# A change to a kernel

A Trainium2 kernel in Tile for eight cores. Each change is traced through the code before it is run; then its result is given, and at the end why.

## The reference

~~~python
import numpy as np
import jax
import jax.numpy as jnp
def _softmax(x, axis=-1):
    return jax.nn.softmax(x, axis=axis)
def _gelu(x):
    return jax.nn.gelu(x, approximate=True)
def _silu(x):
    return jax.nn.silu(x)
def _sigmoid(x):
    return jax.nn.sigmoid(x)
def _layernorm(x, axis=-1, eps=1e-05):
    m = jnp.mean(x, axis=axis, keepdims=True)
    v = jnp.var(x, axis=axis, keepdims=True)
    return (x - m) / jnp.sqrt(v + eps)
def _scatter_add(tgt, idx, src, axis=0):
    return tgt.at[idx].add(src)
def _segment_sum(src, seg, n):
    return jax.ops.segment_sum(src, seg, n)
kernel_name = 'mk_rec_standalone_d1_rec_r8_704400'
def setup_float32(seed: int=0):
    np.random.seed(seed)
    _w = jnp.asarray
    def _rec_inputs():
        import jax
        import jax.numpy as jnp
        _rk = jax.random.key(0)
        r_inputs = -0.00103678 + 1.00048 * jax.random.normal(jax.random.fold_in(_rk, 1), (512, 40, 16), jnp.float32)
        return r_inputs
    r_inputs = _rec_inputs()
    def _L0_rec_setup():
        import jax, jax.numpy as jnp
        import numpy as np
        B, M, D = (256, 40, 16)
        UNITS = [100, 100, 100]
        W_SCALE = 0.05
        key = jax.random.key(0)
        ks = jax.random.split(key, 6)
        inputs = jax.random.normal(ks[0], (B, M, D), dtype=jnp.float32)
        W0 = jax.random.normal(ks[1], (M, M, UNITS[0]), dtype=jnp.float32) * W_SCALE
        W1 = jax.random.normal(ks[2], (M, UNITS[0], UNITS[1]), dtype=jnp.float32) * W_SCALE
        W2 = jax.random.normal(ks[3], (M, UNITS[1], UNITS[2]), dtype=jnp.float32) * W_SCALE
        b0 = jnp.zeros((UNITS[0],), dtype=jnp.float32)
        b1 = jnp.zeros((UNITS[1],), dtype=jnp.float32)
        b2 = jnp.zeros((UNITS[2],), dtype=jnp.float32)
        lin_w = jax.random.normal(ks[4], (sum(UNITS), 1), dtype=jnp.float32) * W_SCALE
        lin_b = jnp.zeros((1,), dtype=jnp.float32)
        return {'inputs': inputs, 'W0': W0, 'W1': W1, 'W2': W2, 'b0': b0, 'b1': b1, 'b2': b2, 'lin_w': lin_w, 'lin_b': lin_b}
    _L0_rec_all = _L0_rec_setup()
    _L0_rec_in = {k: v for k, v in _L0_rec_all.items() if k in ('W0', 'W1', 'W2', 'b0', 'b1', 'b2', 'lin_w', 'lin_b')}
    del _L0_rec_all
    return {'r_inputs': r_inputs, 'L0_rec_W0': _L0_rec_in['W0'], 'L0_rec_W1': _L0_rec_in['W1'], 'L0_rec_W2': _L0_rec_in['W2'], 'L0_rec_b0': _L0_rec_in['b0'], 'L0_rec_b1': _L0_rec_in['b1'], 'L0_rec_b2': _L0_rec_in['b2'], 'L0_rec_lin_w': _L0_rec_in['lin_w'], 'L0_rec_lin_b': _L0_rec_in['lin_b']}
def reference_float32(r_inputs, L0_rec_W0, L0_rec_W1, L0_rec_W2, L0_rec_b0, L0_rec_b1, L0_rec_b2, L0_rec_lin_w, L0_rec_lin_b):
    import jax
    import jax.numpy as jnp
    def _L0_rec_ref(inputs, W0, W1, W2, b0, b1, b2, lin_w, lin_b):
        import jax, jax.numpy as jnp
        import numpy as np
        B, M, D = (256, 40, 16)
        UNITS = [100, 100, 100]
        W_SCALE = 0.05
        Ws = [W0, W1, W2]
        bs = [b0, b1, b2]
        base = inputs
        curr = base
        logit = []
        for Wk, bk in zip(Ws, bs):
            z = jnp.einsum('bid,bjd->bdij', base, curr)
            curr = jnp.einsum('bdij,ijh->bhd', z, Wk) + bk[None, :, None]
            logit.append(curr)
        pooled = jnp.sum(jnp.concatenate(logit, axis=1), axis=-1)
        out = pooled @ lin_w + lin_b
        return out
    y = _L0_rec_ref(r_inputs, L0_rec_W0, L0_rec_W1, L0_rec_W2, L0_rec_b0, L0_rec_b1, L0_rec_b2, L0_rec_lin_w, L0_rec_lin_b)
    return y
_drawn_inputs = setup_float32
def setup_float32(seed=0):
    import zlib
    import numpy as np
    out = dict(_drawn_inputs(seed))
    spreads = {'L0_rec_b0': (0.0, 0.1), 'L0_rec_b1': (0.0, 0.292), 'L0_rec_b2': (0.0, 0.294)}
    factors = {}
    for name, (base, spread) in spreads.items():
        noise = np.random.default_rng([zlib.crc32(name.encode()), seed]).standard_normal(out[name].shape)
        drawn = base * np.exp(spread * noise) if base else spread * noise
        out[name] = jnp.asarray(drawn.astype(out[name].dtype))
    for name, factor in factors.items():
        out[name] = (out[name] * factor).astype(out[name].dtype)
    return out
def setup_inputs():
    return {k: jnp.asarray(v).astype(jnp.bfloat16) for k, v in setup_float32(0).items()}
def reference(**inputs):
    out = reference_float32(**{k: v.astype(jnp.float32) for k, v in inputs.items()})
    return jax.tree.map(lambda v: v.astype(jnp.bfloat16), out)
~~~

## The kernel

This version passes the check below.

~~~python
import numpy as np
import concourse.bass as bass
import concourse.tile as tile
from concourse import mybir
BF16 = mybir.dt.bfloat16
F32 = mybir.dt.float32
MULT = mybir.AluOpType.mult
ADD = mybir.AluOpType.add
COPY = mybir.ActivationFunctionType.Copy
ENG = mybir.EngineType
M = 40
D = 16
H = 100
JL = 13
NC = 8
BK = 5
CH = 8
GR = 24
ROWS = BK * GR
KD = 60
WIN = M + 1
NT = 1024
NG = NC * JL
LC = BK
XROW = 128 - ROWS
KG = [128 if c < LC else ROWS + (c == LC) for c in range(CH)]
KC = [ROWS + (c == LC) for c in range(CH)]
C_ID, C_SEL = KD, KD + H
C_REP = C_SEL + CH * 128
C_END = C_REP + 128
NSEL = M + 1
def input_shard_spec():
    every = ("core_a", "core_b", "hbm")
    return {"r_inputs": (every, None, None), "L0_rec_W2": (every, None, None)}
def _const_table():
    t = np.zeros((H, C_END), np.float32)
    for p in range(H):
        for m in range(KD):
            t[p, m] = float(m % M == p % M)
    for k in range(BK):
        for i in range(GR):
            t[(CH * k + i) % M, C_REP + k * GR + i] = 0.5 if i < CH else 1.0
            for c in range(CH):
                t[CH * k + c, C_SEL + c * 128 + k * GR + i] = 1.0
    for i in range(XROW):
        t[M, C_REP + ROWS + i] = 1.0
        for c in range(LC):
            t[CH * c + i, C_SEL + c * 128 + ROWS + i] = 1.0
    t[M, C_SEL + LC * 128 + ROWS] = 1.0
    t[:H, C_ID:C_SEL] = np.eye(H)
    return t
def _fold_table():
    f = np.zeros((128, 8), np.float32)
    for p in range(128):
        f[p, p // D] = 1.0
    return f
def kernel(tc, ins, outs):
    nc = tc.nc
    x, w0, w1, w2 = ins["r_inputs"], ins["L0_rec_W0"], ins["L0_rec_W1"], ins["L0_rec_W2"]
    b0, b1, b2 = ins["L0_rec_b0"], ins["L0_rec_b1"], ins["L0_rec_b2"]
    lw, lb = ins["L0_rec_lin_w"], ins["L0_rec_lin_b"]
    out = outs[0]
    const_d = nc.inline_tensor(_const_table().astype(mybir.dt.np(BF16)), name="const_c")
    fold_d = nc.inline_tensor(_fold_table(), name="fold_c")
    with tc.sbuf_pool(name="sb", bufs=1) as sb, tc.psum_pool(name="ps", bufs=1) as ps:
        def bank(name):
            return ps.tile([128, 512], F32, name=name, tag="A", bufs=4)
        def pair(name):
            return ps.tile([128, NT], F32, name=name, tag="B", bufs=2)
        vT = sb.tile([M, H], BF16, name="vT")
        row = sb.tile([1, 64], BF16, name="row")
        rows = sb.tile([1, NC, 64], BF16, name="rows")
        w2t = sb.tile([H, 5, H], BF16, name="w2t")
        l2b = sb.tile([H, H], BF16, name="l2b")
        con = sb.tile([128, C_END], BF16, name="con")
        w1t = sb.tile([M, JL, H], BF16, name="w1t")
        xt = sb.tile([128, NT], BF16, name="xt")
        xp = sb.tile([128, NT], BF16, name="xp")
        P = sb.tile([128, CH, NT], BF16, name="P")
        wall = sb.tile([128, NC, H], BF16, name="wall")
        w0n = sb.tile([M, 5, H], BF16, name="w0n")
        w0t = sb.tile([M, 5, H], BF16, name="w0t")
        s0 = sb.tile([M, 5, H], BF16, name="s0")
        gall = sb.tile([128, NC, CH, JL], BF16, name="gall")
        s2 = sb.tile([KD, WIN, JL], BF16, name="s2")
        v2 = sb.tile([H, 1 + KD], BF16, name="v2")
        cs = sb.tile([128, 8, NG], F32, name="cs")
        vq = sb.tile([H, LC, 128], BF16, name="vq")
        R = sb.tile([128, 8], F32, name="R")
        vec = sb.tile([H, 2], BF16, name="vec")
        bt = sb.tile([H, 2], BF16, name="bt")
        lbt = sb.tile([1, 1], BF16, name="lbt")
        fold = sb.tile([128, 8], F32, name="fold")
        with tc.collective(
            replica_groups=[list(range(NC))],
            shared_outs=[vT[:], wall[0:ROWS], gall[0:ROWS], gall[ROWS:128, :, 0:LC, :], rows[:]], sems=4,
        ) as cc, tc.manual_schedule(engines={ENG.PE, ENG.DVE, ENG.Activation, ENG.Pool, ENG.SP}):
            sem_v, sem_w, sem_g, sem_o = cc.sems
            dummy = sb.tile([128, 512], BF16, name="dummy")
            warm = sb.tile([1, 1], F32, name="warm")
            nc.vector.memset(xt[:, 0:512], 1.0)
            nc.vector.memset(dummy[:], 0.0)
            nc.vector.memset(con[:, C_SEL:C_END], 0.0)
            nc.vector.memset(xt[:, 512:NT], 1.0)
            nc.scalar.activation(out=warm[:], in_=dummy[0:1, 0:1], func=COPY)
            pid = nc.scalar.partition_id()
            j0 = (13 * pid - 4 * ((pid + 1) >> 3)).with_bounds(min_val=0, max_val=H - JL)
            nc.sync.dma_start(out=w2t[:], in_=w2[:, :, :].rearrange("k h l -> h k l"))
            nc.sync.dma_start(out=l2b[:], in_=lw[200:300, :].rearrange("l o -> o l").to_broadcast([H, H]))
            xv = x[:, :, :].rearrange("b i d -> i b d")
            def load_x(h):
                nc.sync.dma_start(
                    out=xt[0:M, h * 512:(h + 1) * 512].rearrange("i (b d) -> i b d", d=D),
                    in_=xv[:, h * 32:(h + 1) * 32, :],
                )
            load_x(0)
            nc.sync.dma_start(out=con[0:NSEL, C_SEL:C_END], in_=const_d[0:NSEL, C_SEL:C_END])
            load_x(1)
            nc.scalar.dma_start(out=w1t[:], in_=w1[:, bass.ds(j0, JL), :])
            nc.scalar.dma_start(
                out=w0t[:], in_=w0[:, :, :].rearrange("a (k r) j -> a r k j", r=CH)[:, pid, :, :]
            )
            nc.scalar.dma_start(
                out=w0n[:], in_=w0[:, :, :].rearrange("(k r) a j -> r a k j", r=CH)[pid, :, :, :]
            )
            nc.gpsimd.dma_start(out=con[0:H, 0:C_SEL], in_=const_d[:, 0:C_SEL])
            nc.gpsimd.dma_start(out=vec[:], in_=lw[100:300, :].rearrange("(t h) o -> h (t o)", t=2))
            nc.gpsimd.dma_start(out=wall[ROWS:ROWS + 1, LC, :], in_=b0[:].unsqueeze(0))
            nc.gpsimd.dma_start(
                out=gall[ROWS:ROWS + 1, 0:7, LC, :], in_=lw[0:7 * JL, :].rearrange("(r j) o -> o r j", j=JL)
            )
            nc.gpsimd.dma_start(out=gall[ROWS:ROWS + 1, 7, LC, :], in_=lw[H - JL:H, :].rearrange("j o -> o j"))
            nc.gpsimd.dma_start(out=bt[:, 0:1], in_=b1[:].unsqueeze(1))
            nc.gpsimd.dma_start(out=bt[:, 1:2], in_=b2[:].unsqueeze(1))
            copied = {}
            for c in (6, 7):
                bs = sb.tile([ROWS, NT], BF16, name="bs", tag="bs", bufs=6)
                nc.sync.dma_start(out=bs[:], in_=xt[c:M:CH, :].unsqueeze(1).to_broadcast([BK, GR, NT]))
                copied[c] = bs
            nc.sync.dma_start(out=fold[:], in_=fold_d[:, :])
            nc.sync.dma_start(out=lbt[:], in_=lb[:].unsqueeze(1))
            nc.vector.memset(cs[:, :, 7 * JL:7 * JL + 1], 1.0)
            nc.vector.memset(cs[:, :, 7 * JL + 1:7 * JL + 4], 0.0)
            nc.vector.memset(vq[:], 0.0)
            def fill(n):
                wp = bank("wp")
                for _ in range(n):
                    nc.tensor.matmul(wp[:], lhsT=dummy[:, 0:128], rhs=dummy[:], start=True, stop=True)
            fill(7)
            v5 = sb.tile([H, 5], BF16, name="v5")
            with nc.allow_low_precision("V feeds a bf16 matmul"):
                for k in range(5):
                    junk = sb.tile([H, H], BF16, name="vjunk", tag="vjunk", bufs=2)
                    nc.vector.scalar_tensor_tensor(
                        out=junk[:], in0=w2t[:, k, :], scalar=1.0, in1=l2b[:], op0=MULT, op1=MULT,
                        accum_out=v5[:, k:k + 1],
                    )
            vp = bank("vp")
            nc.tensor.matmul(vp[0:5, 0:H], lhsT=v5[:], rhs=con[0:H, C_ID:C_SEL], start=True, stop=True)
            v5T = sb.tile([5, H], BF16, name="v5T")
            nc.vector.tensor_copy(out=v5T[:], in_=vp[0:5, 0:H])
            inc = cc.remote_dma_broadcast_einops(vT[:], v5T[:], remote_sem=sem_v, repeat="R k h -> S (R k) h")
            wid = con[0:M, 0:KD]
            pieces = dict(copied)
            def spread_half(c, h, dst, lo=C_SEL):
                nc.tensor.matmul(
                    dst, lhsT=con[:, lo + c * 128:lo + (c + 1) * 128], rhs=xt[:, h * 512:(h + 1) * 512],
                    start=True, stop=True,
                )
            def replicate(h):
                xr = bank("xr")
                spread_half(0, h, xr[:], lo=C_REP)
                return xr
            def keep(h, xr):
                nc.vector.tensor_copy(out=xp[:, h * 512:(h + 1) * 512], in_=xr[:])
            def spread(c):
                bp = pair("bp")
                for h in range(2):
                    spread_half(c, h, bp[:, h * 512:(h + 1) * 512])
                pieces[c] = bp
            def evac(c):
                bs = sb.tile([128, NT], BF16, name="bs", tag="bs", bufs=6)
                nc.scalar.activation(out=bs[:], in_=pieces[c][:], func=COPY)
                pieces[c] = bs
            def mult(c, eng=nc.vector):
                n = pieces[c].shape[0]
                eng.tensor_tensor(out=P[0:n, c, :], in0=pieces[c][:], in1=xp[0:n, :], op=MULT)
            def spread_direct(c):
                pieces[c] = [bank("bd"), bank("bd")]
                for h in range(2):
                    spread_half(c, h, pieces[c][h][:])
            def mult_half(c, h, src):
                n = slice(h * 512, (h + 1) * 512)
                nc.vector.tensor_tensor(out=P[:, c, n], in0=src, in1=xp[:, n], op=MULT)
            def spread_in_halves(c):
                bp = pair("bp")
                bs = sb.tile([128, NT], BF16, name="bs", tag="bs", bufs=6)
                pieces[c] = bs
                return bp, bs
            def piece_half(c, h, bp, bs):
                n = slice(h * 512, (h + 1) * 512)
                spread_half(c, h, bp[:, n])
                nc.scalar.activation(out=bs[:, n], in_=bp[:, n], func=COPY)
            w1T = sb.tile([H, JL, KD], BF16, name="w1T")
            def turn_w1(bk, j, n):
                w1p = bank("w1p")
                for o in range(n):
                    nc.tensor.matmul(w1p[0:H, o * KD:(o + 1) * KD], lhsT=w1t[:, j + o, :], rhs=wid, start=True, stop=True)
                dst = w1T[:, j:j + n, :].rearrange("h j k -> h (j k)")
                if bk == 0:
                    nc.scalar.activation(out=dst, in_=w1p[0:H, 0:n * KD], func=COPY)
                else:
                    nc.vector.tensor_copy(out=dst, in_=w1p[0:H, 0:n * KD])
            keep(0, replicate(0))
            first, second = spread_in_halves(0), spread_in_halves(1)
            piece_half(0, 0, *first)
            turn_w1(0, 0, 7)
            turn_w1(1, 7, 6)
            piece_half(1, 0, *second)
            xr1 = replicate(1)
            nc.vector.tensor_copy(out=v2[:, 0:1], in_=vec[:, 0:1])
            nc.gpsimd.tensor_tensor(out=s0[:], in0=w0n[:], in1=w0t[:], op=ADD)
            inc_w = 0
            for k in range(BK):
                for i, n in ((0, min(GR, M - CH * k)), (M - CH * k, GR - M + CH * k)):
                    if n > 0:
                        a, p = (CH * k + i) % M, GR * k + i
                        inc_w += cc.remote_dma_broadcast_einops(
                            wall[p:p + n], s0[a:a + n, k, :], remote_sem=sem_w, repeat="R a j -> S a R j"
                        )
            cc.wait_inc(sem_v, inc, acquire=[vT[:]])
            v2p = bank("v2p")
            nc.tensor.matmul(v2p[0:H, 0:KD], lhsT=vT[:], rhs=wid, start=True, stop=True)
            nc.vector.tensor_copy(out=v2[:, 1:1 + KD], in_=v2p[0:H, 0:KD])
            keep(1, xr1)
            piece_half(0, 1, *first)
            spread_half(1, 1, second[0][:, 512:NT])
            for bk, (j, n) in enumerate(((0, 7), (7, 6))):
                sp = bank("sp")
                spv = sp[0:KD, 0:n * WIN].rearrange("a (j k) -> a j k", k=WIN)
                for o in range(n):
                    nc.tensor.matmul(
                        spv[:, o, :], lhsT=w1T[:, j + o, :], rhs=v2[:, 0:WIN],
                        start=(o == 0), stop=False, skip_group_check=True,
                    )
                nc.tensor.matmul(
                    spv[:, :, 1:WIN], lhsT=v2[:, 1:1 + KD], rhs=w1T[:, j:j + n, 0:M],
                    start=False, stop=True, skip_group_check=True,
                )
                dst = s2[:, :, j:j + n].rearrange("a k j -> a j k")
                if bk == 0:
                    nc.vector.tensor_copy(out=dst, in_=spv)
                else:
                    nc.scalar.activation(out=second[1][:, 512:NT], in_=second[0][:, 512:NT], func=COPY)
                    nc.scalar.activation(out=dst, in_=spv, func=COPY)
            inc_g = 0
            for k in range(BK):
                inc_g += cc.remote_dma_broadcast_einops(
                    gall[GR * k:GR * k + GR].rearrange("a r c j -> a r (c j)"),
                    s2[CH * k:CH * k + GR, 1 + CH * k:1 + CH * k + CH, :].rearrange("a c j -> a (c j)"),
                    remote_sem=sem_g, repeat="R a f -> S a R f",
                )
                if k == 3:
                    mult(1, nc.gpsimd)
            for c in range(LC):
                inc_g += cc.remote_dma_broadcast_einops(
                    gall[ROWS:128, :, c, :], s2[CH * c:CH * c + XROW, 0, :], remote_sem=sem_g,
                    repeat="R i j -> S i R j",
                )
            accC = []
            def layer1(c, first=False, last=False):
                for t in range(8):
                    nc.tensor.matmul(
                        accC[t // 4][:, (t % 4) * H:(t % 4 + 1) * H], lhsT=P[0:KC[c], c, t * 128:(t + 1) * 128],
                        rhs=wall[0:KC[c], c, :], start=(first and t % 4 == 0), stop=last, skip_group_check=True,
                    )
            k0 = sb.tile([1, 1], F32, name="k0")
            for h in range(2):
                mult_half(0, h, pieces[0][:, h * 512:(h + 1) * 512])
            nc.vector.tensor_copy(
                out=vq[:, :, ROWS:128], in_=v2[:, 1:WIN].rearrange("h (c i) -> h c i", i=XROW)
            )
            spread_direct(5)
            for h in range(2):
                mult_half(5, h, pieces[5][h][:])
            for c in (2, 3):
                spread(c)
                evac(c)
            mult(2)
            mult(3, nc.gpsimd)
            cc.wait_inc(sem_w, inc_w, acquire=[wall[0:ROWS]])
            accC += [bank("accC"), bank("accC")]
            layer1(0, first=True)
            spread(4)
            evac(4)
            layer1(5)
            sm = pair("sm")
            for c in range(LC):
                nc.tensor.matmul(sm[:, c:c + 1], lhsT=vq[:, c, :], rhs=bt[:, 0:1], start=True, stop=True)
            nc.tensor.matmul(sm[0:1, 8:9], lhsT=vec[:, 0:1], rhs=bt[:, 0:1], start=True, stop=False)
            nc.tensor.matmul(sm[0:1, 8:9], lhsT=vec[:, 1:2], rhs=bt[:, 1:2], start=False, stop=True)
            layer1(2)
            layer1(1)
            mult(6)
            cc.wait_inc(sem_g, inc_g, acquire=[gall[0:ROWS], gall[ROWS:128, :, 0:LC, :]])
            nc.vector.tensor_copy(out=gall[:, 7, 0:LC, 0], in_=sm[:, 0:LC])
            nc.vector.memset(gall[:, 7, LC:CH, 0:1], 0.0)
            nc.vector.scalar_tensor_tensor(out=k0[:], in0=sm[0:1, 8:9], scalar=float(D), in1=lbt[:], op0=MULT, op1=ADD)
            mult(4)
            mult(7)
            layer1(6)
            layer1(4)
            layer1(3)
            layer1(7, last=True)
            for bk in range(2):
                av = accC[bk][:, 0:4 * H].rearrange("p (t j) -> p t j", j=H)
                nc.scalar.activation(out=cs[:, bk * 4:bk * 4 + 4, 0:7 * JL], in_=av[:, :, 0:7 * JL], func=COPY)
                nc.scalar.activation(out=cs[:, bk * 4:bk * 4 + 4, 7 * JL + 4:NG], in_=av[:, :, 7 * JL:H], func=COPY)
            for t in range(8):
                acc = pair("accG") if t < 2 else bank("accG")
                for c in range(CH):
                    nc.tensor.matmul(
                        acc[:, 0:NG], lhsT=P[0:KG[c], c, t * 128:(t + 1) * 128], rhs=gall[0:KG[c], :, c, :],
                        start=(c == 0), stop=(c == CH - 1),
                    )
                junk = sb.tile([128, NG], F32, name="junk", tag="junk", bufs=2)
                nc.vector.scalar_tensor_tensor(
                    out=junk[:], in0=acc[:, 0:NG], scalar=1.0, in1=cs[:, t, :],
                    op0=MULT, op1=MULT, accum_out=R[:, t:t + 1],
                )
            fin = pair("fin")
            for t in range(8):
                nc.tensor.matmul(fin[0:1, t * 8:(t + 1) * 8], lhsT=R[:, t:t + 1], rhs=fold[:], start=True, stop=True)
            nc.vector.tensor_scalar_add(out=row[:], in0=fin[0:1, 0:64], scalar1=k0[:])
            inc = cc.remote_dma_broadcast_einops(rows[:], row[:], remote_sem=sem_o, repeat="R p f -> S p R f")
            cc.wait_inc(sem_o, inc, acquire=[rows[:]])
        nc.sync.dma_start(out=out[:, :].rearrange("n o -> o n"), in_=rows[:].rearrange("p r f -> p (r f)"))
~~~

## The check

Each version is built for the chip and then run in the instruction-level simulator with its race detector on. The run must end, and the outputs must be finite and agree with the reference within bounds. A version can fail by a data race, a semaphore race, a deadlock, NaN or inf, wrong values, a read of memory that it has not written, or a refusal by the build. The simulator fills memory that was never written with NaN and refuses most reads of bytes that still belong to an earlier tile. Tile gives a tile its slot at its first write; tiles of one tag take their slots in the order in which the code first writes them, while other ready work may be reordered; a deadlock over slots is found when the kernel is built.

## Change 1, to the kernel above

~~~diff
--- before.py
+++ after.py
@@ -11,6 +11,7 @@
 M = 40
 D = 16
 H = 100
+JP = 16
 JL = 13
 NC = 8
 BK = 5
@@ -26,8 +27,11 @@
 KG = [128 if c < LC else ROWS + (c == LC) for c in range(CH)]
 KC = [ROWS + (c == LC) for c in range(CH)]
 C_ID, C_SEL = KD, KD + H
-C_REP = C_SEL + CH * 128
+SPREAD = 4
+C_REP = C_SEL + SPREAD * 128
 C_END = C_REP + 128
+COPIED = (5, 6, 7, 4)
+TWO_ONES = 1.0019378662109375
 NSEL = M + 1
 def input_shard_spec():
     every = ("core_a", "core_b", "hbm")
@@ -40,13 +44,12 @@
     for k in range(BK):
         for i in range(GR):
             t[(CH * k + i) % M, C_REP + k * GR + i] = 0.5 if i < CH else 1.0
-            for c in range(CH):
+            for c in range(SPREAD):
                 t[CH * k + c, C_SEL + c * 128 + k * GR + i] = 1.0
     for i in range(XROW):
         t[M, C_REP + ROWS + i] = 1.0
-        for c in range(LC):
+        for c in range(SPREAD):
             t[CH * c + i, C_SEL + c * 128 + ROWS + i] = 1.0
-    t[M, C_SEL + LC * 128 + ROWS] = 1.0
     t[:H, C_ID:C_SEL] = np.eye(H)
     return t
 def _fold_table():
@@ -81,8 +84,9 @@
         w0n = sb.tile([M, 5, H], BF16, name="w0n")
         w0t = sb.tile([M, 5, H], BF16, name="w0t")
         s0 = sb.tile([M, 5, H], BF16, name="s0")
-        gall = sb.tile([128, NC, CH, JL], BF16, name="gall")
-        s2 = sb.tile([KD, WIN, JL], BF16, name="s2")
+        gall = sb.tile([128, NC, CH, JP], BF16, name="gall")
+        slin = sb.tile([M, JP], BF16, name="slin")
+        s2 = sb.tile([KD, WIN, JP], BF16, name="s2")
         v2 = sb.tile([H, 1 + KD], BF16, name="v2")
         cs = sb.tile([128, 8, NG], F32, name="cs")
         vq = sb.tile([H, LC, 128], BF16, name="vq")
@@ -98,50 +102,55 @@
             sem_v, sem_w, sem_g, sem_o = cc.sems
             dummy = sb.tile([128, 512], BF16, name="dummy")
             warm = sb.tile([1, 1], F32, name="warm")
-            nc.vector.memset(xt[:, 0:512], 1.0)
             nc.vector.memset(dummy[:], 0.0)
+            nc.vector.memset(xt[:, 0:512].bitcast(F32), TWO_ONES)
             nc.vector.memset(con[:, C_SEL:C_END], 0.0)
-            nc.vector.memset(xt[:, 512:NT], 1.0)
-            nc.scalar.activation(out=warm[:], in_=dummy[0:1, 0:1], func=COPY)
-            pid = nc.scalar.partition_id()
-            j0 = (13 * pid - 4 * ((pid + 1) >> 3)).with_bounds(min_val=0, max_val=H - JL)
+            nc.vector.memset(xt[:, 512:NT].bitcast(F32), TWO_ONES)
+            xv = x[:, :, :].rearrange("b i d -> i b d")
+            def load_x(h, eng):
+                eng.dma_start(
+                    out=xt[0:M, h * 512:(h + 1) * 512].rearrange("i (b d) -> i b d", d=D),
+                    in_=xv[:, h * 32:(h + 1) * 32, :],
+                )
             nc.sync.dma_start(out=w2t[:], in_=w2[:, :, :].rearrange("k h l -> h k l"))
             nc.sync.dma_start(out=l2b[:], in_=lw[200:300, :].rearrange("l o -> o l").to_broadcast([H, H]))
-            xv = x[:, :, :].rearrange("b i d -> i b d")
-            def load_x(h):
-                nc.sync.dma_start(
-                    out=xt[0:M, h * 512:(h + 1) * 512].rearrange("i (b d) -> i b d", d=D),
-                    in_=xv[:, h * 32:(h + 1) * 32, :],
-                )
-            load_x(0)
-            nc.sync.dma_start(out=con[0:NSEL, C_SEL:C_END], in_=const_d[0:NSEL, C_SEL:C_END])
-            load_x(1)
-            nc.scalar.dma_start(out=w1t[:], in_=w1[:, bass.ds(j0, JL), :])
-            nc.scalar.dma_start(
+            load_x(0, nc.scalar)
+            nc.scalar.activation(out=warm[:], in_=dummy[0:1, 0:1], func=COPY)
+            pid = nc.sync.partition_id()
+            j0 = (13 * pid - 4 * ((pid + 1) >> 3)).with_bounds(min_val=0, max_val=H - JL)
+            nc.sync.dma_start(out=w1t[:], in_=w1[:, bass.ds(j0, JL), :])
+            nc.sync.dma_start(
                 out=w0t[:], in_=w0[:, :, :].rearrange("a (k r) j -> a r k j", r=CH)[:, pid, :, :]
             )
-            nc.scalar.dma_start(
+            nc.sync.dma_start(
                 out=w0n[:], in_=w0[:, :, :].rearrange("(k r) a j -> r a k j", r=CH)[pid, :, :, :]
             )
+            nc.scalar.dma_start(out=con[0:NSEL, C_SEL:C_END], in_=const_d[0:NSEL, C_SEL:C_END])
+            load_x(1, nc.scalar)
             nc.gpsimd.dma_start(out=con[0:H, 0:C_SEL], in_=const_d[:, 0:C_SEL])
             nc.gpsimd.dma_start(out=vec[:], in_=lw[100:300, :].rearrange("(t h) o -> h (t o)", t=2))
             nc.gpsimd.dma_start(out=wall[ROWS:ROWS + 1, LC, :], in_=b0[:].unsqueeze(0))
             nc.gpsimd.dma_start(
-                out=gall[ROWS:ROWS + 1, 0:7, LC, :], in_=lw[0:7 * JL, :].rearrange("(r j) o -> o r j", j=JL)
-            )
-            nc.gpsimd.dma_start(out=gall[ROWS:ROWS + 1, 7, LC, :], in_=lw[H - JL:H, :].rearrange("j o -> o j"))
+                out=gall[ROWS:ROWS + 1, 0:7, LC, 0:JL], in_=lw[0:7 * JL, :].rearrange("(r j) o -> o r j", j=JL)
+            )
+            nc.gpsimd.dma_start(out=gall[ROWS:ROWS + 1, 7, LC, 0:JL], in_=lw[H - JL:H, :].rearrange("j o -> o j"))
             nc.gpsimd.dma_start(out=bt[:, 0:1], in_=b1[:].unsqueeze(1))
             nc.gpsimd.dma_start(out=bt[:, 1:2], in_=b2[:].unsqueeze(1))
             copied = {}
-            for c in (6, 7):
-                bs = sb.tile([ROWS, NT], BF16, name="bs", tag="bs", bufs=6)
+            for c in COPIED:
+                bs = sb.tile([ROWS, NT], BF16, name="bs", tag="bs", bufs=CH)
                 nc.sync.dma_start(out=bs[:], in_=xt[c:M:CH, :].unsqueeze(1).to_broadcast([BK, GR, NT]))
                 copied[c] = bs
+                if c < LC:
+                    nc.sync.dma_start(out=P[ROWS:128, c, :], in_=xt[c:M:LC, :])
             nc.sync.dma_start(out=fold[:], in_=fold_d[:, :])
             nc.sync.dma_start(out=lbt[:], in_=lb[:].unsqueeze(1))
+            nc.vector.memset(P[96:128, LC, :].bitcast(F32), TWO_ONES)
+            nc.vector.memset(s2[:], 0.0)
+            nc.vector.memset(slin[:], 0.0)
+            nc.vector.memset(vq[:], 0.0)
             nc.vector.memset(cs[:, :, 7 * JL:7 * JL + 1], 1.0)
             nc.vector.memset(cs[:, :, 7 * JL + 1:7 * JL + 4], 0.0)
-            nc.vector.memset(vq[:], 0.0)
             def fill(n):
                 wp = bank("wp")
                 for _ in range(n):
@@ -179,7 +188,7 @@
                     spread_half(c, h, bp[:, h * 512:(h + 1) * 512])
                 pieces[c] = bp
             def evac(c):
-                bs = sb.tile([128, NT], BF16, name="bs", tag="bs", bufs=6)
+                bs = sb.tile([128, NT], BF16, name="bs", tag="bs", bufs=CH)
                 nc.scalar.activation(out=bs[:], in_=pieces[c][:], func=COPY)
                 pieces[c] = bs
             def mult(c, eng=nc.vector):
@@ -194,7 +203,7 @@
                 nc.vector.tensor_tensor(out=P[:, c, n], in0=src, in1=xp[:, n], op=MULT)
             def spread_in_halves(c):
                 bp = pair("bp")
-                bs = sb.tile([128, NT], BF16, name="bs", tag="bs", bufs=6)
+                bs = sb.tile([128, NT], BF16, name="bs", tag="bs", bufs=CH)
                 pieces[c] = bs
                 return bp, bs
             def piece_half(c, h, bp, bs):
@@ -207,19 +216,15 @@
                 for o in range(n):
                     nc.tensor.matmul(w1p[0:H, o * KD:(o + 1) * KD], lhsT=w1t[:, j + o, :], rhs=wid, start=True, stop=True)
                 dst = w1T[:, j:j + n, :].rearrange("h j k -> h (j k)")
-                if bk == 0:
-                    nc.scalar.activation(out=dst, in_=w1p[0:H, 0:n * KD], func=COPY)
-                else:
-                    nc.vector.tensor_copy(out=dst, in_=w1p[0:H, 0:n * KD])
+                nc.scalar.activation(out=dst, in_=w1p[0:H, 0:n * KD], func=COPY)
             keep(0, replicate(0))
-            first, second = spread_in_halves(0), spread_in_halves(1)
+            first = spread_in_halves(0)
             piece_half(0, 0, *first)
             turn_w1(0, 0, 7)
             turn_w1(1, 7, 6)
-            piece_half(1, 0, *second)
             xr1 = replicate(1)
             nc.vector.tensor_copy(out=v2[:, 0:1], in_=vec[:, 0:1])
-            nc.gpsimd.tensor_tensor(out=s0[:], in0=w0n[:], in1=w0t[:], op=ADD)
+            nc.vector.tensor_tensor(out=s0[:], in0=w0n[:], in1=w0t[:], op=ADD)
             inc_w = 0
             for k in range(BK):
                 for i, n in ((0, min(GR, M - CH * k)), (M - CH * k, GR - M + CH * k)):
@@ -228,13 +233,16 @@
                         inc_w += cc.remote_dma_broadcast_einops(
                             wall[p:p + n], s0[a:a + n, k, :], remote_sem=sem_w, repeat="R a j -> S a R j"
                         )
+            mult_half(0, 0, pieces[0][:, 0:512])
             cc.wait_inc(sem_v, inc, acquire=[vT[:]])
             v2p = bank("v2p")
             nc.tensor.matmul(v2p[0:H, 0:KD], lhsT=vT[:], rhs=wid, start=True, stop=True)
             nc.vector.tensor_copy(out=v2[:, 1:1 + KD], in_=v2p[0:H, 0:KD])
             keep(1, xr1)
             piece_half(0, 1, *first)
-            spread_half(1, 1, second[0][:, 512:NT])
+            spread(1)
+            evac(1)
+            mult_half(0, 1, pieces[0][:, 512:NT])
             for bk, (j, n) in enumerate(((0, 7), (7, 6))):
                 sp = bank("sp")
                 spv = sp[0:KD, 0:n * WIN].rearrange("a (j k) -> a j k", k=WIN)
@@ -251,8 +259,8 @@
                 if bk == 0:
                     nc.vector.tensor_copy(out=dst, in_=spv)
                 else:
-                    nc.scalar.activation(out=second[1][:, 512:NT], in_=second[0][:, 512:NT], func=COPY)
                     nc.scalar.activation(out=dst, in_=spv, func=COPY)
+            nc.vector.tensor_copy(out=slin[:, 0:JL], in_=s2[0:M, 0, 0:JL])
             inc_g = 0
             for k in range(BK):
                 inc_g += cc.remote_dma_broadcast_einops(
@@ -261,12 +269,11 @@
                     remote_sem=sem_g, repeat="R a f -> S a R f",
                 )
                 if k == 3:
-                    mult(1, nc.gpsimd)
-            for c in range(LC):
-                inc_g += cc.remote_dma_broadcast_einops(
-                    gall[ROWS:128, :, c, :], s2[CH * c:CH * c + XROW, 0, :], remote_sem=sem_g,
-                    repeat="R i j -> S i R j",
-                )
+                    mult(5, nc.gpsimd)
+            inc_g += cc.remote_dma_broadcast_einops(
+                gall[ROWS:128, :, 0:LC, :], slin[:].rearrange_multi_partition("(i c) j -> i c j", c=LC),
+                remote_sem=sem_g, repeat="R i c j -> S i R c j",
+            )
             accC = []
             def layer1(c, first=False, last=False):
                 for t in range(8):
@@ -275,43 +282,37 @@
                         rhs=wall[0:KC[c], c, :], start=(first and t % 4 == 0), stop=last, skip_group_check=True,
                     )
             k0 = sb.tile([1, 1], F32, name="k0")
-            for h in range(2):
-                mult_half(0, h, pieces[0][:, h * 512:(h + 1) * 512])
-            nc.vector.tensor_copy(
-                out=vq[:, :, ROWS:128], in_=v2[:, 1:WIN].rearrange("h (c i) -> h c i", i=XROW)
-            )
-            spread_direct(5)
-            for h in range(2):
-                mult_half(5, h, pieces[5][h][:])
             for c in (2, 3):
                 spread(c)
                 evac(c)
+            mult(1)
+            nc.vector.tensor_copy(
+                out=vq[:, :, ROWS:128], in_=v2[:, 1:WIN].rearrange("h (i c) -> h c i", c=LC)
+            )
+            mult(6)
             mult(2)
-            mult(3, nc.gpsimd)
+            mult(7)
             cc.wait_inc(sem_w, inc_w, acquire=[wall[0:ROWS]])
             accC += [bank("accC"), bank("accC")]
             layer1(0, first=True)
-            spread(4)
-            evac(4)
-            layer1(5)
+            layer1(1)
+            layer1(6)
             sm = pair("sm")
             for c in range(LC):
                 nc.tensor.matmul(sm[:, c:c + 1], lhsT=vq[:, c, :], rhs=bt[:, 0:1], start=True, stop=True)
             nc.tensor.matmul(sm[0:1, 8:9], lhsT=vec[:, 0:1], rhs=bt[:, 0:1], start=True, stop=False)
             nc.tensor.matmul(sm[0:1, 8:9], lhsT=vec[:, 1:2], rhs=bt[:, 1:2], start=False, stop=True)
             layer1(2)
-            layer1(1)
-            mult(6)
             cc.wait_inc(sem_g, inc_g, acquire=[gall[0:ROWS], gall[ROWS:128, :, 0:LC, :]])
+            mult(3)
             nc.vector.tensor_copy(out=gall[:, 7, 0:LC, 0], in_=sm[:, 0:LC])
             nc.vector.memset(gall[:, 7, LC:CH, 0:1], 0.0)
             nc.vector.scalar_tensor_tensor(out=k0[:], in0=sm[0:1, 8:9], scalar=float(D), in1=lbt[:], op0=MULT, op1=ADD)
             mult(4)
-            mult(7)
-            layer1(6)
-            layer1(4)
+            layer1(5)
+            layer1(7)
             layer1(3)
-            layer1(7, last=True)
+            layer1(4, last=True)
             for bk in range(2):
                 av = accC[bk][:, 0:4 * H].rearrange("p (t j) -> p t j", j=H)
                 nc.scalar.activation(out=cs[:, bk * 4:bk * 4 + 4, 0:7 * JL], in_=av[:, :, 0:7 * JL], func=COPY)
@@ -320,7 +321,7 @@
                 acc = pair("accG") if t < 2 else bank("accG")
                 for c in range(CH):
                     nc.tensor.matmul(
-                        acc[:, 0:NG], lhsT=P[0:KG[c], c, t * 128:(t + 1) * 128], rhs=gall[0:KG[c], :, c, :],
+                        acc[:, 0:NG], lhsT=P[0:KG[c], c, t * 128:(t + 1) * 128], rhs=gall[0:KG[c], :, c, 0:JL],
                         start=(c == 0), stop=(c == CH - 1),
                     )
                 junk = sb.tile([128, NG], F32, name="junk", tag="junk", bufs=2)
~~~

### Trace

1. The diff, in order.
   - New constants: `JP = 16`, `SPREAD = 4`, `COPIED = (5, 6, 7, 4)`, `TWO_ONES`. `C_REP` drops to `C_SEL + 512`.
   - `_const_table`: both selector loops run over `SPREAD`. The ones entry of chunk 5 goes.
   - `gall` and `s2` get 16 columns; new tile `slin` [40, 16].
   - Memsets of `xt` through an F32 bitcast. The x loads and the selector load move to the Activation queue; `pid`, `w1t`, `w0t` and `w0n` move to SP.
   - Chunks 4 to 7 come by DMA into `bs` (`bufs=CH`). `P[ROWS:128, 4]` is written by DMA from `xt[4:M:LC]`, and `P[96:128, 5]` by memset.
   - Both `w1T` evacuations go to Activation; the `s0` add goes to Vector. Chunk 1 uses `spread` and `evac`.
   - Five linear-row broadcasts become one, from `slin`. The `vq` view becomes `"h (i c) -> h c i"`.
   - The order of `mult` and `layer1` changes. The accG matmul reads `0:JL`.

2. Does `TWO_ONES` give two bf16 ones? bf16 1.0 is 0x3F80, so the word is 0x3F803F80. Its mantissa field is 0x3F80 = 16256, and 16256 / 8388608 = 0.00193787, which matches the constant. Each 512-column half becomes 256 words. Row 40 of `xt` stays 1.0, because `load_x` writes only rows 0 to 39.

3. Are the `bs` slots enough? Chunks 5, 6, 7 and 4 take four, and `spread_in_halves(0)` with `evac` of 1, 2 and 3 takes four more. That is eight tiles in eight slots, with no reuse. Growth is two tiles of 2048 bytes, plus about 1.6 KiB from the wider `gall` and `s2`, so no space question arises.

4. PSUM tag B: chunk 0, chunk 1, chunk 2, chunk 3, `sm`, two accG, `fin`, on two slots.
   - Chunk 2 needs slot 0 after `piece_half(0, 1)`, whose evacuation is earlier in program order. Chunk 3 needs chunk 1's `evac`. `sm` needs chunk 2's. None waits on later work.
   - Tag A: `wp`, `vp`, `xr`, `w1p`, `w1p`, `xr`, `v2p`, `sp`, `sp`, `accC`, `accC`. The second `xr` is held until `keep(1, xr1)`, and `v2p` takes another slot. The two `sp` tiles come after that `keep`. The two `bd` banks are gone. No cycle is visible.

5. Who writes each row of P that a matmul reads?
   - Chunks 0 to 3: `pieces[c]` has 128 rows, so `mult` fills 0 to 127.
   - Chunk 4: `mult(4)` has n = 120, and the DMA fills 120 to 127 from rows 4, 9, ..., 39, which is eight rows.
   - Chunk 5: the memset puts ones in 96 to 127, then `mult(5, nc.gpsimd)` overwrites 0 to 119. Row 120 remains 1.0 for the bias, as `KC[5] = 121` needs. The overlap on 96 to 119 is an ordinary tile dependency.
   - Chunks 6 and 7 read 120 rows. Nothing unwritten is met.

6. Are the padding columns of `s2` and `slin` written? `nc.vector.memset(s2[:], 0.0)` and the one on `slin` precede the copies into columns 0 to 12, so the remote sends carry zeros in 13 to 15. The accG matmul reads `0:JL` only, and row 120 of chunk 5 gets its 13 columns from `lw`.

7. Semaphores. `inc_g` sums the five `gall[GR*k...]` sends and one linear send before `cc.wait_inc(sem_g, inc_g, ...)`. Each core makes the same calls, and the acquired regions are the ones shared. `mult(3)` and `mult(4)` after the wait depend on local data, and all sends that `inc_g` counts come earlier in the program. No wait goes missing with the removed loop.

8. Is the linear part still consistent between its two factors? The accG matmul sums `P[120+i, c] * gall[120+i, r, c, j]` over i and c, so both must carry the same field index.
   - gall side: `slin[:].rearrange_multi_partition("(i c) j -> i c j", c=LC)` puts field 5i + c at row 120+i, chunk c. At i = 0 the chunks 0 to 4 get fields 0, 1, 2, 3, 4. At i = 3, c = 2 it is field 17. At i = 7, c = 3 it is field 38.
   - vq side: `"h (i c) -> h c i"` also gives field 5i + c, so the bias term in `sm` agrees with gall.
   - P side, chunk 4: `xt[4:40:5]` gives field 5i + 4, which agrees.
   - P side, chunks 0 to 3: the unchanged line `t[CH * c + i, C_SEL + c * 128 + ROWS + i] = 1.0` selects field 8c + i. `xp` row 120+i is the replicated ones row (`t[M, C_REP + ROWS + i] = 1.0`), so P holds x[8c + i] unchanged.

9. Compare by hand. c = 0: P holds fields 0, 1, 2, ..., 7, while gall holds 0, 5, 10, ..., 35; only i = 0 agrees. c = 1, i = 0: P holds field 8, gall field 1. c = 2, i = 3: P holds 19, gall 17. c = 3, i = 7: P holds 31, gall 38. Equality needs 7c = 4i, which for c at most 3 and i at most 7 holds only at (0, 0). So 31 of the 40 products pair the wrong field. Could a later line rewrite those rows of P for chunks 0 to 3? The new `nc.sync.dma_start(out=P[ROWS:128, c, :], ...)` is under `if c < LC` inside `for c in COPIED`, and only 4 passes. `mult_half(0, ...)`, `mult(1)`, `mult(2)` and `mult(3)` write all 128 rows from the selector. Nothing closes it.

10. Does the size matter? `s2[i, 0, j]` is a sum of 100 products of two 0.05 weights, about 0.025. Over 40 fields that is about 0.16 per j. Times a layer-1 value near 2 over 100 units and 16 columns it comes to about 12, against a total output near 40. A mispaired sum of that kind is far beyond bf16 rounding. All values stay finite.

11. One further access: the `slin` view steps partitions in a later dimension. The Trainium skill's DMA page warns that such an SBUF-side pattern mis-addresses. What `rearrange_multi_partition` emits is not printed, so this stays open; a mis-address there would also disturb the linear term.

12. Forecast: slots, waits, written bytes and ones rows close. The certain fault, on every schedule, is the 8c + i selector against the 5i + c coefficient layout, so the run should end with finite but wrong outputs.

Verdict before the run: it gives wrong values (chance of passing: 4 in 100).

### Result

The version gave wrong values.

~~~text
AssertionError: relative error 3.974153e-01 > 2e-2
assert 0.3974152514868835 < 0.02
~~~

## Trying a fix

Steps 8 and 9 found this fault: the relative error 3.974153e-01 against 2e-2 fits their 31 mispaired products. The selector loop over `SPREAD` must place field `LC * i + c` at row `ROWS + i`; mending it there keeps the single `slin` broadcast and the `vq` view.

~~~diff
--- before.py
+++ after.py
@@ -50,5 +50,5 @@
         t[M, C_REP + ROWS + i] = 1.0
         for c in range(SPREAD):
-            t[CH * c + i, C_SEL + c * 128 + ROWS + i] = 1.0
+            t[LC * i + c, C_SEL + c * 128 + ROWS + i] = 1.0
     t[:H, C_ID:C_SEL] = np.eye(H)
     return t
~~~

Chunks 0 to 3 now select fields 5i + c, chunk 4 already carries 5i + 4, and `slin` and `vq` use the same order, so all 40 fields pair once. The largest selected row is 38, inside the 41 loaded rows. Only table values change, so slots, counts and written bytes stay as traced. The remaining risk is what `rearrange_multi_partition` emits, or a second value fault hidden under the first error. Chance of passing: 91 in 100.

The patched version passed the check.

The run confirms that one table line, the 5i + c selector for chunks 0 to 3, brings the outputs within the bound, and that no second value fault above it was hidden. It does not isolate the `vq` view or the `slin` send, and the patched version was not run on a chip. The patch cures the fault and gives up nothing of the change: the single linear broadcast stays. The other way to mend it is to bring three places back to 8c + i: the `slin` view, the `vq` view and the DMA into `P[ROWS:128, 4]`; that would keep the single broadcast too.

## Why change 1 failed

Rows that a matmul contracts must name the same field in both operands. The rule comes from the code: the accG matmul adds `P[120+i, c] * gall[120+i, r, c, j]`. Before the change the unchanged selector line was right, because `s2[CH * c:CH * c + XROW, 0, :]` and `"h (c i) -> h c i"` used 8c + i too. A chip would be harmed as well, since the constant table itself is wrong.

The trace in hindsight. The forecast was right, and steps 8 and 9 decided it; their count of mispaired products recounts correctly. Step 3 is false in "about 1.6 KiB from the wider `gall` and `s2`": 384 bytes plus 246 make 630 bytes a partition, and `con` shrinks by 1024. Step 4's list for tag A leaves out the six `bank("accG")` tiles of `t` 2 to 7; the version built and ran, so they brought no deadlock. Step 10's output "near 40" is a guess; the message confirms only a large error. Step 11 rested on the unprinted lowering of `rearrange_multi_partition`. The patched version keeps that view and passed, so the view did not fail in the simulator; the run settles nothing about the chip, where the Trainium skill's warning on later-dimension partition steps stays open.

To carry over. When a change renumbers the rows of one matmul operand, write the index formula of every producer of the other operand, constant tables included, and compare them at a few points away from zero.
